# Rework of the token-embedding and first-QKV stretch of the stage order: copies of h for the second image, the split of the QKV low halves, and the projection-bias load

A Trainium2 kernel in raw Bass, reviewed for correctness before it was run.

## The reference

~~~python
import numpy as np
import jax
import jax.numpy as jnp
def _softmax(x, axis=-1):
    return jax.nn.softmax(x, axis=axis)
def _gelu(x):
    return jax.nn.gelu(x, approximate=True)
def _silu(x):
    return jax.nn.silu(x)
def _sigmoid(x):
    return jax.nn.sigmoid(x)
def _layernorm(x, axis=-1, eps=1e-05):
    m = jnp.mean(x, axis=axis, keepdims=True)
    v = jnp.var(x, axis=axis, keepdims=True)
    return (x - m) / jnp.sqrt(v + eps)
def _scatter_add(tgt, idx, src, axis=0):
    return tgt.at[idx].add(src)
def _segment_sum(src, seg, n):
    return jax.ops.segment_sum(src, seg, n)
kernel_name = 'mk_vit_tower_d1_tok_img768_r4_dde462'
def setup_inputs(seed: int=0):
    np.random.seed(seed)
    _w = jnp.asarray
    def _rec_inputs():
        import jax
        import jax.numpy as jnp
        _rk = jax.random.key(seed)
        x = -0.00040386 + 0.999972 * jax.random.normal(jax.random.fold_in(_rk, 1), (2, 3, 64, 64), jnp.float32)
        return x
    x = _rec_inputs()
    def _L0_tok_setup():
        import jax, jax.numpy as jnp
        import numpy as np
        PATCH = 4
        SHIFT = PATCH // 2
        EMBED = 192
        PATCH_DIM = 3 * 3 * PATCH * PATCH
        key = jax.random.key(seed)
        k1, k2 = jax.random.split(key)
        x = jax.random.normal(k1, (64, 3, 64, 64), dtype=jnp.float32)
        ln_gamma = jnp.ones((PATCH_DIM,), dtype=jnp.float32)
        ln_beta = jnp.zeros((PATCH_DIM,), dtype=jnp.float32)
        W = jax.random.normal(k2, (PATCH_DIM, EMBED), dtype=jnp.float32) * 0.02
        b = jnp.zeros((EMBED,), dtype=jnp.float32)
        return {'x': x, 'ln_gamma': ln_gamma, 'ln_beta': ln_beta, 'W': W, 'b': b}
    _L0_tok_all = _L0_tok_setup()
    _L0_tok_in = {k: v for k, v in _L0_tok_all.items() if k in ('ln_gamma', 'ln_beta', 'W', 'b')}
    del _L0_tok_all
    def _L0_attn_setup():
        import jax, jax.numpy as jnp
        import numpy as np
        B, S, D, H = (8, 256, 192, 12)
        HS = D // H
        key = jax.random.key(seed)
        k1, k2, k3 = jax.random.split(key, 3)
        x = jax.random.normal(k1, (B, S, D), dtype=jnp.float32)
        W_attn = jax.random.normal(k2, (D, 3 * H * HS), dtype=jnp.float32) * 0.02
        b_attn = jnp.zeros((3 * H * HS,), dtype=jnp.float32)
        W_proj = jax.random.normal(k3, (H * HS, D), dtype=jnp.float32) * 0.02
        b_proj = jnp.zeros((D,), dtype=jnp.float32)
        return {'x': x, 'W_attn': W_attn, 'b_attn': b_attn, 'W_proj': W_proj, 'b_proj': b_proj}
    _L0_attn_all = _L0_attn_setup()
    _L0_attn_in = {k: v for k, v in _L0_attn_all.items() if k in ('W_attn', 'b_attn', 'W_proj', 'b_proj')}
    del _L0_attn_all
    def _L0_ffn_setup():
        import jax, jax.numpy as jnp
        import numpy as np
        DIM = 192
        HIDDEN = 192
        NUM_EXPERTS = 4
        B, S = (16, 512)
        key = jax.random.key(seed)
        ks = jax.random.split(key, 7)
        sd = 1.0 / np.sqrt(DIM)
        sh = 1.0 / np.sqrt(HIDDEN)
        return {'x': jax.random.normal(ks[0], (B, S, DIM), dtype=jnp.float32), 'router_w': jax.random.uniform(ks[1], (DIM, NUM_EXPERTS), jnp.float32, -sd, sd), 'router_b': jax.random.uniform(ks[2], (NUM_EXPERTS,), jnp.float32, -sd, sd), 'w1': jax.random.uniform(ks[3], (NUM_EXPERTS, DIM, HIDDEN), jnp.float32, -sd, sd), 'b1': jax.random.uniform(ks[4], (NUM_EXPERTS, HIDDEN), jnp.float32, -sd, sd), 'w2': jax.random.uniform(ks[5], (NUM_EXPERTS, HIDDEN, DIM), jnp.float32, -sd, sd), 'b2': jax.random.uniform(ks[6], (NUM_EXPERTS, DIM), jnp.float32, -sd, sd)}
    _L0_ffn_all = _L0_ffn_setup()
    _L0_ffn_in = {k: v for k, v in _L0_ffn_all.items() if k in ('router_w', 'router_b', 'w1', 'b1', 'w2', 'b2')}
    del _L0_ffn_all
    return {'x': x, 'L0_tok_ln_gamma': _L0_tok_in['ln_gamma'], 'L0_tok_ln_beta': _L0_tok_in['ln_beta'], 'L0_tok_W': _L0_tok_in['W'], 'L0_tok_b': _L0_tok_in['b'], 'L0_attn_W_attn': _L0_attn_in['W_attn'], 'L0_attn_b_attn': _L0_attn_in['b_attn'], 'L0_attn_W_proj': _L0_attn_in['W_proj'], 'L0_attn_b_proj': _L0_attn_in['b_proj'], 'L0_ffn_router_w': _L0_ffn_in['router_w'], 'L0_ffn_router_b': _L0_ffn_in['router_b'], 'L0_ffn_w1': _L0_ffn_in['w1'], 'L0_ffn_b1': _L0_ffn_in['b1'], 'L0_ffn_w2': _L0_ffn_in['w2'], 'L0_ffn_b2': _L0_ffn_in['b2']}
def reference(x, L0_tok_ln_gamma, L0_tok_ln_beta, L0_tok_W, L0_tok_b, L0_attn_W_attn, L0_attn_b_attn, L0_attn_W_proj, L0_attn_b_proj, L0_ffn_router_w, L0_ffn_router_b, L0_ffn_w1, L0_ffn_b1, L0_ffn_w2, L0_ffn_b2):
    import jax
    import jax.numpy as jnp
    def _L0_tok_ref(x, ln_gamma, ln_beta, W, b):
        import jax, jax.numpy as jnp
        import numpy as np
        PATCH = 4
        SHIFT = PATCH // 2
        EMBED = 192
        PATCH_DIM = 3 * 3 * PATCH * PATCH
        s = SHIFT
        p = PATCH
        xp = jnp.pad(x, ((0, 0), (0, 0), (s, s), (s, s)))
        x_up = xp[..., :-2 * s, s:-s]
        x_left = xp[..., s:-s, :-2 * s]
        out = jnp.concatenate([x, x_up, x_left], axis=1)
        B, C, H, Wd = out.shape
        h, w = (H // p, Wd // p)
        out = out.reshape(B, C, h, p, w, p).transpose(0, 2, 4, 3, 5, 1).reshape(B, h * w, p * p * C)
        mu = jnp.mean(out, axis=-1, keepdims=True)
        var = jnp.var(out, axis=-1, keepdims=True)
        out = (out - mu) * jax.lax.rsqrt(var + 1e-05) * ln_gamma + ln_beta
        return out @ W + b
    def _L0_attn_ref(x, W_attn, b_attn, W_proj, b_proj):
        import jax, jax.numpy as jnp
        import numpy as np
        B, S, D, H = (8, 256, 192, 12)
        HS = D // H
        b, s, d = x.shape
        qkv = (x @ W_attn + b_attn).reshape(b, s, 3, H, HS)
        q, k, v = (qkv[:, :, 0], qkv[:, :, 1], qkv[:, :, 2])
        scale = jnp.sqrt(jnp.asarray(HS, dtype=x.dtype))
        scores = jnp.einsum('bqhd,bkhd->bhqk', q, k) / scale
        causal = jnp.tril(jnp.ones((s, s), dtype=bool))
        scores = jnp.where(causal, scores, -jnp.inf)
        attn = jax.nn.softmax(scores, axis=-1)
        out = jnp.einsum('bhqk,bkhd->bqhd', attn, v).reshape(b, s, H * HS)
        return out @ W_proj + b_proj
    def _L0_ffn_ref(x, router_w, router_b, w1, b1, w2, b2):
        import jax, jax.numpy as jnp
        import numpy as np
        DIM = 192
        HIDDEN = 192
        NUM_EXPERTS = 4
        B, S = (16, 512)
        logits = jnp.einsum('bsd,de->bse', x, router_w) + router_b
        probs = jax.nn.softmax(logits, axis=-1)
        idx = jnp.argmax(probs, axis=-1)
        dispatch = jax.nn.one_hot(idx, NUM_EXPERTS, dtype=x.dtype)
        h = jnp.einsum('bsd,edh->besh', x, w1) + b1[None, :, None, :]
        h = jax.nn.gelu(h, approximate=False)
        y = jnp.einsum('besh,ehd->besd', h, w2) + b2[None, :, None, :]
        out = jnp.einsum('besd,bse->bsd', y, dispatch)
        out = out + x
        return out
    h = _L0_tok_ref(x, L0_tok_ln_gamma, L0_tok_ln_beta, L0_tok_W, L0_tok_b)
    h = h + _L0_attn_ref(_layernorm(h, axis=-1), L0_attn_W_attn, L0_attn_b_attn, L0_attn_W_proj, L0_attn_b_proj)
    h = h + _L0_ffn_ref(_layernorm(h, axis=-1), L0_ffn_router_w, L0_ffn_router_b, L0_ffn_w1, L0_ffn_b1, L0_ffn_w2, L0_ffn_b2)
    return h
_drawn_inputs = setup_inputs
def setup_inputs(seed=0):
    import zlib
    import numpy as np
    out = dict(_drawn_inputs(seed))
    spreads = {'L0_tok_ln_gamma': (1.0, 0.2),
     'L0_tok_ln_beta': (0.0, 0.1),
     'L0_tok_b': (0.0, 0.1),
     'L0_attn_b_attn': (0.0, 0.1),
     'L0_attn_b_proj': (0.0, 0.1)}
    factors = {'L0_ffn_b1': 4.78}
    for name, (base, spread) in spreads.items():
        noise = np.random.default_rng([zlib.crc32(name.encode()), seed]).standard_normal(out[name].shape)
        drawn = base * np.exp(spread * noise) if base else spread * noise
        out[name] = jnp.asarray(drawn.astype(out[name].dtype))
    for name, factor in factors.items():
        out[name] = (out[name] * factor).astype(out[name].dtype)
    return out
~~~

## The kernel before

This version passed the check below.

Parts that the change does not touch are left out, as marked.

~~~python
import concourse.bass as bass
from concourse import mybir
from contextlib import ExitStack
def vit_tower(nc, x, tok_gamma, tok_beta, tok_w, tok_b, w_attn, b_attn, w_proj, b_proj,
              router_w, router_b, w1, b1, w2, b2, out):
    fp32 = mybir.dt.float32
    fp32r = mybir.dt.float32r
    bf16 = mybir.dt.bfloat16
    ALU = mybir.AluOpType
    ACT = mybir.ActivationFunctionType
    AX = mybir.AxisListType
    P = 128
    B, C, IMG, _ = x.shape
    PATCH = 4
    SHIFT = PATCH // 2
    G = IMG // PATCH
    ROWS = C * PATCH
    KINDS = 3
    FK = ROWS * PATCH
    F = KINDS * FK
    FB = F - P
    D = tok_w.shape[1]
    DB = D - P
    S = G * G
    TPB = S // P
    NT = B * TPB
    TOK = B * S
    H = 12
    HS = D // H
    HG = 4
    NG = H // HG
    UNITS = B * NG
    PAIRS = H // 2
    SLOT = 4 * HS
    NE, HID = router_w.shape[1], w1.shape[2]
    NH = NE * HID
    HC = NH // P
    TOK_EPS = 1e-5
    EPS = 1e-5
    SCALE = float(HS) ** -0.5
    MASKED = -1e30
    START = (36,)
    FILL = {"tok_t": (0, 2, 0, 0), "tok": (0, 13, 0, 0), "x2_t": (0, 2)}
    STEADY = {("max_t", 0): (("pv", 0), 4),
              ("qkv", 3): (("pv", 0), 4), ("scores", 2): (("pv", 0), 4)}
    OFF = float(2 ** 30)
    ctx = ExitStack()
    with ctx:
        def sb(name, shape, dt=fp32):
            return ctx.enter_context(nc.sbuf_tensor(name, shape, dt))
        def sem(name):
            return ctx.enter_context(nc.semaphore(name))
# ... lines 53 to 55 left out
        patches = sb("patches", [B * G, G, F])
        tokens = sb("tokens", [P, NT, F])
        tokw_a = sb("tokw_a", [P, D])
        tokw_b = sb("tokw_b", [FB + 1, D])
# ... lines 60 to 75 left out
        projw = sb("projw", [P, NG, TPB, D])
        projb = sb("projb", [P, D])
        w2_sb = sb("w2_sb", [P, HC, D])
        b2_sb = sb("b2_sb", [NE, D])
# ... lines 80 to 93 left out
        first_wins = sb("first_wins", [P, TPB, NE])
        stats = sb("stats", [P, NT, 6])
        mv = sb("mv", [P, NT, 2])
        var_eps = sb("var_eps", [P, NT])
        rstd = sb("rstd", [P, NT])
        xn = sb("xn", [P, NT, D])
        xs = sb("xs", [P, NT, 2, D], fp32r)
        xt = sb("xt", [P, 3, TOK], fp32r)
        ft_a = sb("ft_a", [P, TOK])
        ft_b = sb("ft_b", [FB + 1, TOK])
        h = sb("h", [P, NT, D])
        halves = sb("halves", [P, 2, 2 * H, 4, HS], fp32r)
        qk_t = sb("qk_t", [P, NG, 4, TOK], fp32r)
        v_aug = sb("v_aug", [P, NT, 2 * H + 1, HS])
        neg_max = sb("neg_max", [P, 2, TPB, HG])
        max_parts = sb("max_parts", [P, 2, TPB, 2, HG], bf16)
        max_t = sb("max_t", [2 * HG, 2, S], bf16)
        probs = sb("probs", [P, 2, HG * (S + P)])
        recip = sb("recip", [P, 2, P])
        ctx_t = sb("ctx_t", [P, B, NG, P])
        best = sb("best", [P, NT])
        tie = sb("tie", [P, NT, NE])
        onehot = sb("onehot", [P, NT, NE])
        onehot_t = sb("onehot_t", [NE, TOK], fp32r)
        others_t = sb("others_t", [NE + 2, TOK], fp32r)
        hidden = sb("hidden", [P, B, HC, S])
        skip = sb("skip", [P, NT, D])
        result = sb("result", [P, NT, D])
        big = [ctx.enter_context(nc.psum_tensor(f"big{i}", [P, 3 * 512], fp32)) for i in range(2)]
        small = [ctx.enter_context(nc.psum_tensor(f"small{i}", [P, 512], fp32)) for i in range(2)]
        ORDER = []
        ORDER += [(stage, int(n)) for stage, n in (use.split() for use in (
            "tok_t 0, tok_t 1, tok 0, tok 1, split 0, x2_t 0, x2_t 1, tok_t 2, tok_t 3, qkv 0, qkv 1, tok 2, tok 3,"
            "v 0, v 1, turn 0, split 1, turn 1,"
            "scores 0, x2_t 2, x2_t 3, qkv 2, v 2, max_t 0, weights 0, scores 1, expo 0, qkv 3, v 3, max_t 1, turn 2, scores 2, turn 3, pv 0, max_t 2, expo 1,"
            "scores 3, expo 2, pv 1, max_t 3, scores 4, expo 3, pv 2, max_t 4, scores 5, expo 4,"
            "proj 0, pv 3, max_t 5, expo 5, norm 0, split 2, pv 4, x3_t 0, pv 5, route 0, hidden 0, proj 1, more 0,"
            "onehot_t 0, more 1, mask 0, norm 1, split 3, y 0, x3_t 1, y 1, route 1, hidden 1, onehot_t 1,"
            "more 2, more 3, mask 1, y 2, y 3").split(","))]
        BIG = [use for use in ORDER if use[0] in ("qkv", "turn", "scores", "expo", "x3_t", "hidden")]
        def small_bank(use):
            if use[0] in ("tok_t", "tok", "x2_t", "y"):
                return use[1] % 2
            return int(use[0] == "pv" and use[1] < UNITS - 1 or use in (("route", 0), ("onehot_t", 0)))
        SMALL = [[use for use in ORDER if use not in BIG and use[0] not in ("v", "split", "weights", "norm", "more", "mask") and small_bank(use) == w]
                 for w in range(2)]
        def big_use(what):
            n = BIG.index(what)
            return n % 2, n // 2
        def small_use(what):
            w = 0 if what in SMALL[0] else 1
            return w, SMALL[w].index(what)
        img_in, up_in, zero_in = sem("img_in"), sem("up_in"), sem("zero_in")
        first_in = sem("first_in")
        pad_done = sem("pad_done")
        patches_done = sem("patches_done")
        tokens_in = [sem(f"tokens_in{t}") for t in range(NT)]
        tokw_in, qkvw_in, projw_in, rw_in = sem("tokw_in"), sem("qkvw_in"), sem("projw_in"), sem("rw_in")
        projb_in, h_biased = sem("projb_in"), sem("h_biased")
        w1_in, w2_in = sem("w1_in"), sem("w2_in")
        gb_in = sem("gb_in")
        consts = sem("consts")
        idents = sem("idents")
        ones_set = sem("ones_set")
        ftb_full, ftb_done = sem("ftb_full"), sem("ftb_done")
        stats_done, aggr_done = sem("stats_done"), sem("aggr_done")
        dve_step = sem("dve_step")
        pool_step = sem("pool_step")
        var_done = sem("var_done")
        rstd_done = sem("rstd_done")
        xn_done = sem("xn_done")
        ft_done, x2t_done, x3t_done = sem("ft_done"), sem("x2t_done"), sem("x3t_done")
        hi_done, lo_done = sem("hi_done"), sem("lo_done")
        turn_full = sem("turn_full")
        turned = [sem(f"turned{g}") for g in range(NG)]
# ... lines 169 to 189 left out
        small_full = [sem(f"small_full{i}") for i in range(2)]
        h_in, h_out, logit_in, max_done = sem("h_in"), sem("h_out"), sem("logit_in"), sem("max_done")
        warm_set, recip_done, proj_zero = sem("warm_set"), sem("recip_done"), sem("proj_zero")
        block = ctx.enter_context(nc.Block())
        def cols(t):
            return slice(P * t, P * t + P)
        def regroup(queue, t):
            i0 = B * (G // TPB) * (t % TPB) + t // TPB
            queue.dma_start(tokens[:, t, :],
                            patches[i0:i0 + B * (G // TPB) - 1:B, :, :]).then_inc(tokens_in[t], 16)
        def load_chunks(queue, dst, rows, done, blocks=1):
            for c, p0, r0, r1 in ((0, 0, 0, P), (1, 0, P, D), (1, DB, 0, DB), (2, 0, DB, D)):
                d = dst[p0:p0 + r1 - r0, c, :]
                if blocks > 1:
                    d = d.rearrange("d (e n) -> d e n", e=blocks)
                queue.dma_start(d, rows(slice(r0, r1))).then_inc(done, 16)
        @block.sync
        def _(sp):
            x_rows = x.rearrange("b c (i r) w -> b i c (r w)", r=PATCH)
            for b in range(B):
                sp.dma_start(img[b:B * G:B, :, :].rearrange("i (c r) w -> i c (r w)", c=C),
                             x_rows[b]).then_inc(img_in, 16)
            sp.dma_start(first_up[:, :, SHIFT:PATCH, :], x[:, :, 0:SHIFT, :]).then_inc(first_in, 16)
            planes = tok_w.rearrange("(q c) n -> c q n", c=F // 16)
            sp.dma_start(tokw_a[:], planes[0:P // 16]).then_inc(tokw_in, 16)
            sp.dma_start(tokw_b[0:FB, :], planes[P // 16:]).then_inc(tokw_in, 16)
            sp.wait_ge(patches_done, 4)
            for t in (0, 2):
                regroup(sp, t)
            sp.dma_start(tokw_b[FB:FB + 1, :], tok_b.rearrange("(a n) -> a n", a=1)).then_inc(tokw_in, 16)
            load_chunks(sp, qkvw, lambda r: w_attn[r], qkvw_in)
            sp.dma_start(projb[:], b_proj.rearrange("(a n) -> a n", a=1).to_broadcast([P, D])).then_inc(projb_in, 16)
            sp.wait_ge(bias_split, 1)
            for i in range(2):
                sp.dma_start(qkv_bias[i:i + 1, :].bitcast(fp32), bias_parts[:, i, 0:NB1].bitcast(fp32)).then_inc(bias_rows, 16)
                sp.dma_start(r_bias[i:i + 1, :].bitcast(fp32), bias_parts[0:NE, i, NB1 + NB2:].bitcast(fp32)).then_inc(bias_rows, 16)
            sp.wait_ge(proj_zero, 1)
            heads = w_proj.rearrange("(g j d) n -> j d g n", g=NG, j=HG)
            for j in range(HG):
                for i in range(TPB):
                    p0 = HS * (TPB * j + i)
                    sp.dma_start(projw[p0:p0 + HS, :, i, :], heads[j]).then_inc(projw_in, 16)
            load_chunks(sp, rw, lambda r: router_w[r], rw_in)
            w1_v = w1.rearrange("e d n -> d e n")
            load_chunks(sp, w1_sb, lambda r: w1_v[r], w1_in, NE)
            sp.dma_start(w2_sb[:], w2.rearrange("e n d -> (e n) d").rearrange("(c p) d -> p c d", p=P))\
                .then_inc(w2_in, 16)
            sp.dma_start(b2_sb[:], b2).then_inc(w2_in, 16)
            sp.wait_ge(hid_set, 1)
            for i in range(2):
                sp.dma_start(hid_rows[NE + i:NE + i + 1, :].bitcast(fp32),
                             bias_parts[:, i, NB1:NB1 + NB2].bitcast(fp32)).then_inc(hid_b1, 16)
            for t in range(NT):
                sp.wait_ge(result_done, t + 1)
                sp.dma_start(out[t // TPB, cols(t % TPB), :], result[:, t, :]).then_inc(out_done, 16)
            sp.wait_ge(out_done, 16 * NT)
        @block.gpsimd
        def _(pool):
            step = [0]
            def link(ins):
                step[0] += 1
                ins.then_inc(pool_step, 1)
                pool.wait_ge(pool_step, step[0])
            link(nc.gpsimd.memset(ident[:], 0.0))
            link(nc.gpsimd.affine_select(out=ident[:], in_=ident[:], compare_op=ALU.not_equal, fill=1.0,
                                         base=0, pattern=[[-1, P]], channel_multiplier=1))
            nc.gpsimd.tensor_copy(ident_b[:], ident[:]).then_inc(idents, 1)
# ... lines 257 to 263 left out
            pool.wait_ge(bias_zero, 1)
            with nc.allow_non_contiguous_dma(reason="small vectors"):
                pool.dma_start(bias_in[:, 0:NB1], b_attn.rearrange("(p c) -> p c", c=NB1)).then_inc(bias_loaded, 16)
                pool.dma_start(bias_in[:, NB1:NB1 + NB2],
# ... lines 268 to 293 left out
            def skips(b):
                pool.wait_ge(xn_done, 2 * NT + TPB * b + TPB)
                s = slice(TPB * b, TPB * b + TPB)
                nc.gpsimd.tensor_tensor(skip[:, s, :], h[:, s, :], xn[:, s, 0:D], ALU.add)\
                    .then_inc(skip_done, 1)
            def low_halves(lo, w, hi, c):
                return nc.gpsimd.tensor_tensor(lo[:, c, :], w[:, c, :], hi[:, c, :].bitcast(fp32), ALU.subtract)
            rstds(0)
            rstds(1)
            for stage, n in ORDER:
                if stage == "expo":
                    causal(n)
                if stage == "tok" and n % TPB == TPB - 1:
                    rstds(n // TPB)
                    if n < TPB:
# ... lines 309 to 317 left out
                if stage == "weights":
                    pool.wait_ge(projb_in, 16)
                    for b in range(B):
                        pool.wait_ge(xn_done, NT + TPB * b + TPB)
                        s = slice(TPB * b, TPB * b + TPB)
                        nc.gpsimd.tensor_tensor(h[:, s, :], h[:, s, :], projb[:].unsqueeze(1).to_broadcast([P, TPB, D]),
# ... lines 324 to 334 left out
        def _(act):
            def affine_in(n, vec):
                planes = vec.rearrange("(q c a) -> c q a", c=F // 16, a=1)
                with nc.allow_non_contiguous_dma(reason="a small vector"):
                    act.dma_start(gb_a[:, n:n + 1], planes[0:P // 16]).then_inc(gb_in, 16)
                    act.dma_start(gb_b[0:FB, n:n + 1], planes[P // 16:]).then_inc(gb_in, 16)
            for b in range(B):
                rows = x[b, :, SHIFT:IMG - SHIFT, :].rearrange("c (i r) w -> i c (r w)", r=PATCH)
                act.dma_start(img_up[B + b:B * G:B, :, :].rearrange("i (c r) w -> i c (r w)", c=C),
                              rows).then_inc(up_in, 16)
            affine_in(0, tok_gamma)
            act.wait_ge(patches_done, 4)
            regroup(act, 1)
            affine_in(1, tok_beta)
            act.wait_ge(warm_set, 1)
            nc.scalar.activation(first_act[:], warm[:, 0:1], ACT.Identity)
            def small_in(what):
                w, n = small_use(what)
                act.wait_ge(small_full[w], n + 1)
                return w
            def tok_turned(t):
                w = small_in(("tok_t", t))
                nc.scalar.activation(ft_a[:, cols(t)], small[w][:, 0:P], ACT.Identity, bias=gb_a[:, 1:2],
                                     scale=gb_a[:, 0:1]).then_inc(ft_done, 1)
            def turned_copy(t):
                w = small_in(("x2_t", t))
                nc.scalar.activation(xt[:, :, cols(t)], small[w][:, 0:3 * P].rearrange("p (c q) -> p c q", c=3),
                                     ACT.Copy).then_inc(x2t_done, 1)
            def x_high(n):
                for t in range(TPB * (n % B), TPB * (n % B) + TPB):
                    act.wait_ge(xn_done, NT * (1 + n // B) + t + 1)
                    nc.scalar.activation(xs[:, t, 0, :], xn[:, t, :], ACT.Copy).then_inc(xhi_done, 1)
            def split_high(t):
                a, n = big_use(("qkv", t))
                act.wait_ge(qk_full, t + 1)
                if t >= 2:
                    a2, n2 = big_use(("turn", t - 2))
                    act.wait_ge(big_full[a2], n2 + 1)
                q = big[a][:, 0:D].rearrange("p (n d) -> p n d", n=H)
                k = big[a][:, D:2 * D].rearrange("p (n d) -> p n d", n=H)
                nc.scalar.activation(halves[:, t % 2, 0:H, 0:2, :], q.unsqueeze(2).to_broadcast([P, H, 2, HS]),
                                     ACT.Copy).then_inc(hi_done, 1)
                nc.scalar.activation(halves[:, t % 2, H:2 * H, 0:4:2, :],
                                     k.unsqueeze(2).to_broadcast([P, H, 2, HS]), ACT.Copy).then_inc(hi_done, 1)
            def values_in(t):
                a, n = big_use(("qkv", t))
                act.wait_ge(big_full[a], n + 1)
                v = big[a][:, 512:512 + D].rearrange("p (n d) -> p n d", n=H)
                nc.scalar.activation(v_aug[:, t, 1:2 * H:2, :], v, ACT.Copy).then_inc(v_done, 1)
            def turned_halves(t):
                a, m = big_use(("turn", t))
                for g in (0, 2):
                    if g == 0:
                        act.wait_ge(turn_full, 2 * t + 1)
                    else:
                        act.wait_ge(big_full[a], m + 1)
                    nc.scalar.activation(qk_t[:, g, :, cols(t)],
                                         big[a][:, 512 * g:512 * g + 512].rearrange("p (n q) -> p n q", n=4),
                                         ACT.Copy).then_inc(turned[g], 1)
            def max_rows(u):
                w = small_in(("max_t", u))
                if u >= 2:
                    a, n = big_use(("expo", u - 2))
                    act.wait_ge(big_full[a], n + 1)
                src = small[w][0:2 * HG, 0:P].bitcast(bf16)
                nc.scalar.activation(max_t[:, u % 2, :], src, ACT.Copy).then_inc(maxt_done, 1)
            def exps(u):
                a, n = big_use(("expo", u))
                act.wait_ge(big_full[a], n + 1)
                if u >= 2:
                    w, m = small_use(("pv", u - 2))
                    act.wait_ge(small_full[w], m + 1)
                nc.scalar.activation(probs[:, u % 2, :], big[a][:, :], ACT.Exp, scale=SCALE).then_inc(exp_done, 1)
            def gelu(b):
                a, _ = big_use(("hidden", b))
                for c in range(0, HC, 2):
                    act.wait_ge(hidden_full, (HC * b + c) // 2 + 1)
                    nc.scalar.activation(hidden[:, b, c:c + 2, :],
                                         big[a][:, S * c:S * (c + 2)].rearrange("p (c q) -> p c q", c=2),
                                         ACT.Gelu).then_inc(hidden_done, 1)
            def qkvw_high(c):
                nc.scalar.activation(qkvw_hi[:, c, :], qkvw[:, c, :], ACT.Copy).then_inc(qkvw_hi_done, 1)
            act.wait_ge(gb_in, 16 * 4)
            act.wait_ge(ones_set, 2)
            for stage, n in ORDER:
                if stage == "tok_t":
                    tok_turned(n)
                if (stage, n) == ("tok_t", 1):
                    act.wait_ge(qkvw_in, 16 * 4)
                    qkvw_high(0)
                    qkvw_high(1)
                if stage == "weights":
                    act.wait_ge(rw_in, 16 * 4)
                    nc.scalar.activation(rw_hi[:], rw[:], ACT.Copy).then_inc(weights_hi, 1)
                    act.wait_ge(w2_in, 16 * 2)
                    nc.scalar.activation(b2_hi[:], b2_sb[:], ACT.Copy).then_inc(weights_hi, 1)
                    act.wait_ge(w1_in, 16 * 4)
                    for c in range(3):
                        nc.scalar.activation(w1_hi[:, c, :], w1_sb[:, c, :], ACT.Copy).then_inc(weights_hi, 1)
                if stage == "split":
                    x_high(n)
                if (stage, n) == ("split", 0):
                    qkvw_high(2)
                if stage == "x2_t":
                    turned_copy(n)
                if stage == "qkv":
                    split_high(n)
                if stage == "v":
                    values_in(n)
                if stage == "turn":
                    turned_halves(n)
                if stage == "max_t":
                    max_rows(n)
                if stage == "expo":
                    exps(n)
                if stage == "x3_t":
                    a, m = big_use(("x3_t", n))
                    act.wait_ge(big_full[a], m + 1)
                    for i in range(TPB):
                        nc.scalar.activation(xt[:, :, cols(TPB * n + i)],
                                             big[a][:, 512 * i:512 * i + 3 * P].rearrange("p (c q) -> p c q", c=3),
                                             ACT.Copy).then_inc(x3t_done, 1)
                if stage == "mask":
                    gelu(n)
        @block.vector
        def _(dve):
            step = [0]
            def link(ins):
                step[0] += 1
                ins.then_inc(dve_step, 1)
                dve.wait_ge(dve_step, step[0])
            def small_in(what):
                w, n = small_use(what)
                dve.wait_ge(small_full[w], n + 1)
                return w
# ... lines 470 to 496 left out
            def variances(b, eps):
                ts = range(TPB * b, TPB * b + TPB)
                stats_of[0] += TPB
                dve.wait_ge(stats_done, stats_of[0])
                for t in ts:
                    nc.vector.bn_aggr(mv[:, t, :], stats[:, t, :]).then_inc(aggr_done, 1)
                dve.wait_ge(aggr_done, stats_of[0])
                nc.vector.tensor_scalar(var_eps[:, ts[0]:ts[-1] + 1], mv[:, ts[0]:ts[-1] + 1, 1], eps, None,
                                        ALU.add).then_inc(var_done, 1)
            def normalise(src, b, width):
                n_rstd[0] += 1
                dve.wait_ge(rstd_done, n_rstd[0])
                for t in range(TPB * b, TPB * b + TPB):
                    nc.vector.tensor_scalar(xn[:, t, 0:width], src[:, t, :], mv[:, t, 0:1], rstd[:, t:t + 1],
                                            ALU.subtract, ALU.mult).then_inc(xn_done, 1)
            def split_low(t):
                a, _ = big_use(("qkv", t))
                dve.wait_ge(hi_done, 2 * t + 2)
                q = big[a][:, 0:D].rearrange("p (n d) -> p n d", n=H)
                k = big[a][:, D:2 * D].rearrange("p (n d) -> p n d", n=H)
                wide = [P, H, 2, HS]
                for x_, rows, slots in ((q, slice(0, H), slice(2, 4)), (k, slice(H, 2 * H), slice(1, 4, 2))):
                    nc.vector.tensor_tensor(
                        halves[:, t % 2, rows, slots, :], x_.unsqueeze(2).to_broadcast(wide),
                        halves[:, t % 2, rows, 0, :].bitcast(fp32).unsqueeze(2).to_broadcast(wide),
                        ALU.subtract).then_inc(lo_done, 1)
# ... lines 523 to 527 left out
            def maxima(u):
                a = big_in(("scores", u))
                if u >= 2:
                    w, n = small_use(("max_t", u - 2))
                    dve.wait_ge(small_full[w], n + 1)
                p = u % 2
# ... lines 534 to 543 left out
            def context(u):
                w = small_in(("pv", u))
                nc.vector.reciprocal(recip[:, u % 2, :], small[w][:, P:2 * P]).then_inc(recip_done, 1)
                dve.wait_ge(recip_done, u + 1)
                nc.vector.tensor_tensor(ctx_t[:, u // NG, u % NG, :], small[w][:, 0:P], recip[:, u % 2, :],
                                        ALU.mult).then_inc(pv_out, 1)
            def attention_out(b):
                w = small_in(("proj", b))
                dve.wait_ge(h_biased, b + 1)
                s = slice(TPB * b, TPB * b + TPB)
                nc.vector.tensor_tensor(h[:, s, :], small[w][:, 0:TPB * D].rearrange("p (t d) -> p t d", t=TPB),
                                        h[:, s, :], ALU.add).then_inc(h_out, 1)
                dve.wait_ge(h_out, b + 1)
                for t in (TPB * b, TPB * b + 1):
                    nc.vector.bn_stats(stats[:, t, :], h[:, t, :]).then_inc(stats_done, 1)
            def route(b):
                w = small_in(("route", b))
                s = slice(TPB * b, TPB * b + TPB)
                logit = small[w][:, 0:TPB * NE].rearrange("p (t e) -> p t e", t=TPB)
                top = best[:, s].unsqueeze(2).to_broadcast([P, TPB, NE])
                link(nc.vector.tensor_reduce(best[:, s], logit, AX.X, ALU.max))
                nc.vector.tensor_tensor(tie[:, s, :], logit, top, ALU.is_equal).then_inc(logit_in, 1)
# ... lines 566 to 570 left out
            def onehot_rows(b):
                w = small_in(("onehot_t", b))
                s = slice(S * b, S * b + S)
                dve.wait_ge(others_set, 1)
                nc.vector.tensor_scalar(others_t[0:NE, s], small[w][0:NE, 0:S], 1.0, None,
                                        ALU.subtract).then_inc(onehott_done, 1)
                nc.vector.tensor_copy(onehot_t[:, s], small[w][0:NE, 0:S]).then_inc(onehott_done, 1)
            def last_sum(t):
                w = small_in(("y", t))
                dve.wait_ge(skip_done, t // TPB + 1)
                nc.vector.tensor_tensor(result[:, t, :], small[w][:, 0:D], skip[:, t, :],
                                        ALU.add).then_inc(result_done, 1)
            nc.vector.memset(v_aug[:, :, 0:2 * H + 1:2, :], 0.0).then_inc(ones_set, 1)
            dve.wait_ge(bias_loaded, 16 * 3)
            nc.vector.tensor_copy(bias_parts[:, 0, :], bias_in[:]).then_inc(bias_hi, 1)
            dve.wait_ge(bias_hi, 1)
            nc.vector.tensor_tensor(bias_parts[:, 1, :], bias_in[:], bias_parts[:, 0, :].bitcast(fp32),
                                    ALU.subtract).then_inc(bias_split, 1)
            nc.vector.memset(ones_r[:].bitcast(fp32), 1.0).then_inc(ones_set, 1)
            def tok_turned(t):
                dve.wait_ge(gb_in, 16 * 4)
                dve.wait_ge(ones_set, 1)
                dve.wait_ge(ftb_full, t + 1)
                nc.vector.tensor_scalar(ft_b[0:FB, cols(t)], big[1][0:FB, 512 * (t % 2):512 * (t % 2) + P],
                                        gb_b[:, 0:1], gb_b[:, 1:2], ALU.mult, ALU.add).then_inc(ftb_done, 1)
            for b in range(B):
                for t in (TPB * b, TPB * b + 1):
                    dve.wait_ge(tokens_in[t], 16)
                    nc.vector.bn_stats(stats[:, t, :], tokens[:, t, :]).then_inc(stats_done, 1)
                variances(b, TOK_EPS)
                if b == 0:
                    normalise(tokens, b, F)
            for stage, n in ORDER:
                if stage == "tok":
                    w = small_in(("tok", n))
                    nc.vector.bn_stats(stats[:, n, :], small[w][:, 0:D]).then_inc(stats_done, 1)
                if stage == "proj":
                    attention_out(n)
                if stage == "tok" and n % TPB == TPB - 1:
                    variances(n // TPB, EPS)
                    for t in (n - 1, n):
                        w, _ = small_use(("tok", t))
                        nc.vector.tensor_copy(h[:, t, :], small[w][:, 0:D]).then_inc(h_in, 1)
                    dve.wait_ge(h_in, n + 1)
                    normalise(h, n // TPB, D)
                if stage == "proj":
                    variances(n, EPS)
                if stage == "tok_t":
                    tok_turned(n)
                if (stage, n) == ("tok_t", 1):
                    normalise(tokens, 1, F)
                if stage == "norm":
                    normalise(h, n, D)
                if stage == "split":
                    for t in range(TPB * (n % B), TPB * (n % B) + TPB):
                        dve.wait_ge(xhi_done, NT * (n // B) + t + 1)
                        nc.vector.tensor_tensor(xs[:, t, 1, :], xn[:, t, :], xs[:, t, 0, :].bitcast(fp32),
                                                ALU.subtract).then_inc(xlo_done, 1)
                    if n == 0:
                        dve.wait_ge(qkvw_hi_done, 2)
                        nc.vector.tensor_tensor(qkvw_lo[:, 1, :], qkvw[:, 1, :], qkvw_hi[:, 1, :].bitcast(fp32),
                                                ALU.subtract).then_inc(qkvw_lo_rest, 1)
                if (stage, n) == ("turn", 3):
                    nc.vector.memset(others_t[:].bitcast(fp32), 1.0).then_inc(others_set, 1)
                    dve.wait_ge(consts, 4)
                    nc.vector.tensor_copy(hid_rows[:], expert_rows[:]).then_inc(hid_set, 1)
                if stage == "qkv":
                    split_low(n)
                if stage == "turn":
                    turned_halves(n)
                if stage == "scores":
                    maxima(n)
                if stage == "pv":
                    context(n)
                if stage == "route":
                    route(n)
                if stage == "onehot_t":
                    onehot_rows(n)
                if stage == "y":
                    last_sum(n)
        @block.tensor
        def _(pe):
            def read_by(what):
                stage, n = what
                return {
                    "tok_t": (ft_done, n + 1), "tok": (h_in, n + 1), "x2_t": (x2t_done, n + 1),
                    "qkv": (lo_done, 2 * n + 2), "turn": (turned[0], n + 1),
                    "scores": (max_done, 2 * n + 2), "max_t": (maxt_done, n + 1),
                    "expo": (exp_done, n + 1), "pv": (pv_out, n + 1),
                    "proj": (h_out, n + 1),
                    "x3_t": (x3t_done, 2 * n + 2), "route": (logit_in, n + 1),
                    "onehot_t": (onehott_done, 2 * n + 2), "hidden": (hidden_done, HC // 2 * (n + 1)),
                    "y": (result_done, n + 1),
                }[stage]
            def ready(what):
                w, n = small_use(what)
                if n:
                    pe.wait_ge(*read_by(SMALL[w][n - 1]))
                return w
            def big_ready(what):
                a, n = big_use(what)
                if n:
                    last = BIG[2 * (n - 1) + a]
                    pe.wait_ge(*read_by(last))
                    if last[0] == "qkv":
                        pe.wait_ge(v_done, last[1] + 1)
                    if last[0] == "turn":
                        pe.wait_ge(turned[1], last[1] + 1)
                        pe.wait_ge(turned[2], last[1] + 1)
# ... lines 680 to 682 left out
            def turn_tokens(t):
                w = ready(("tok_t", t))
                nc.tensor.transpose(small[w][:, 0:P], xn[:, t, 0:P], ident[:]).then_inc(small_full[w], 1)
                if t >= 2:
                    pe.wait_ge(ftb_done, t - 1)
                nc.tensor.transpose(big[1][0:FB, 512 * (t % 2):512 * (t % 2) + P], xn[:, t, P:F], ident[:])\
                    .then_inc(ftb_full, 1)
            def turn_rows(o, t):
# ... lines 691 to 697 left out
            def rows_out(what, xa, xb, wa, wb, width):
                w = ready(what)
                t = what[1]
                mm(small[w][:, 0:width], xa[:, cols(t)], wa, stop=False)
                mm(small[w][:, 0:width], xb[:, cols(t)], wb, start=False).then_inc(small_full[w], 1)
            def qkv(t, o, c0, c1):
                a, _ = big_use(("qkv", t))
                mm(big[a][:, o:o + c1 - c0], ones_r[:], qkv_bias[:, c0:c1], stop=False)
                for n, (k, w) in enumerate(products(c0, c1, qkvw_hi, qkvw_lo)):
                    if t == 0 and n == 3:
                        pe.wait_ge(qkvw_lo_done, 1)
                        pe.wait_ge(qkvw_lo_rest, 1)
                    last = mm(big[a][:, o:o + c1 - c0], xt[:, k, cols(t)], w, start=False, stop=(n == 4))
                return last
            def turn_halves(t):
                a = big_ready(("turn", t))
                pe.wait_ge(lo_done, 2 * t + 2)
                pe.wait_ge(hi_done, 2 * t + 2)
# ... lines 716 to 724 left out
            def qk(hd, which, b, c0, c1):
                r = SLOT * (hd % 2)
                return qk_t[r:r + SLOT, hd // HG, 2 * which + hd % HG // 2, S * b + c0:S * b + c1]
            def scores(u):
                a = big_ready(("scores", u))
                b, g = u // NG, u % NG
# ... lines 731 to 835 left out
            for stage, n in ORDER:
# ... lines 837 to 851 left out
                if stage == "x2_t":
                    w = ready(("x2_t", n))
                    pe.wait_ge(xlo_done, n + 1)
                    turn_rows(small[w], n).then_inc(small_full[w], 1)
                    if n < TPB:
                        keep_warm(FILL["x2_t"][n])
                if stage == "qkv":
# ... lines 859 to 861 left out
                    if n == 1:
                        pe.wait_ge(ftb_done, NT)
                    pe.wait_ge(x2t_done, n + 1)
                    qkv(n, 0, 0, 2 * D).then_inc(qk_full, 1)
                if stage == "v":
                    a, _ = big_use(("qkv", n))
                    qkv(n, 512, 2 * D, 3 * D).then_inc(big_full[a], 1)
                if stage == "turn":
                    turn_halves(n)
# ... lines 871 to 883 left out
                if stage == "x3_t":
                    a = big_ready(("x3_t", n))
                    pe.wait_ge(xlo_done, NT + TPB * (n + 1))
                    turn_rows(big[a], TPB * n)
                    turn_rows(big[a][:, 512:], TPB * n + 1).then_inc(big_full[a], 1)
# ... lines 889 to 923 left out
_INS = ['x', 'L0_tok_ln_gamma', 'L0_tok_ln_beta', 'L0_tok_W', 'L0_tok_b', 'L0_attn_W_attn', 'L0_attn_b_attn',
        'L0_attn_W_proj', 'L0_attn_b_proj', 'L0_ffn_router_w', 'L0_ffn_router_b', 'L0_ffn_w1', 'L0_ffn_b1',
        'L0_ffn_w2', 'L0_ffn_b2']
def kernel(**inputs):
# ... lines 928 to 933 left out
    for name in _INS:
        a = _np.ascontiguousarray(inputs[name])
        arrays[f"in_{name}_dram"] = a
        args.append(nc.dram_tensor(f"in_{name}_dram", a.shape, _mybir.dt.from_np(a.dtype), kind="ExternalInput").ap())
    out = nc.dram_tensor("out_dram", (2, 256, 192), _mybir.dt.float32, kind="ExternalOutput").ap()
# ... lines 939 to 942 left out
~~~

## The change

The change shortens the stretch between the first QKV product and the first attention scores. Token tiles 2 and 3 are embedded straight after `qkv 0`, and their copy from PSUM into `h` moves to the scalar engine, so that the vector engine keeps only the statistics and the normalisation. New stages `low` and `xn` let the vector engine place `split_low` and the second image's `normalise` separately from `qkv` and `tok`. The projection-bias load goes behind the small bias rows that the first QKV product needs sooner.

~~~diff
--- before.py
+++ after.py
@@ -122,11 +122,11 @@
         big = [ctx.enter_context(nc.psum_tensor(f"big{i}", [P, 3 * 512], fp32)) for i in range(2)]
         small = [ctx.enter_context(nc.psum_tensor(f"small{i}", [P, 512], fp32)) for i in range(2)]
         ORDER = []
         ORDER += [(stage, int(n)) for stage, n in (use.split() for use in (
-            "tok_t 0, tok_t 1, tok 0, tok 1, split 0, x2_t 0, x2_t 1, tok_t 2, tok_t 3, qkv 0, qkv 1, tok 2, tok 3,"
-            "v 0, v 1, turn 0, split 1, turn 1,"
-            "scores 0, x2_t 2, x2_t 3, qkv 2, v 2, max_t 0, weights 0, scores 1, expo 0, qkv 3, v 3, max_t 1, turn 2, scores 2, turn 3, pv 0, max_t 2, expo 1,"
+            "tok_t 0, tok_t 1, tok 0, tok 1, split 0, x2_t 0, x2_t 1, tok_t 2, tok_t 3, qkv 0, tok 2, tok 3, low 0, xn 1, qkv 1, v 0, low 1,"
+            "v 1, turn 0, turn 1, split 1,"
+            "scores 0, x2_t 2, x2_t 3, qkv 2, low 2, v 2, max_t 0, weights 0, scores 1, expo 0, qkv 3, low 3, v 3, max_t 1, turn 2, scores 2, turn 3, pv 0, max_t 2, expo 1,"
             "scores 3, expo 2, pv 1, max_t 3, scores 4, expo 3, pv 2, max_t 4, scores 5, expo 4,"
             "proj 0, pv 3, max_t 5, expo 5, norm 0, split 2, pv 4, x3_t 0, pv 5, route 0, hidden 0, proj 1, more 0,"
             "onehot_t 0, more 1, mask 0, norm 1, split 3, y 0, x3_t 1, y 1, route 1, hidden 1, onehot_t 1,"
             "more 2, more 3, mask 1, y 2, y 3").split(","))]
@@ -134,9 +134,9 @@
         def small_bank(use):
             if use[0] in ("tok_t", "tok", "x2_t", "y"):
                 return use[1] % 2
             return int(use[0] == "pv" and use[1] < UNITS - 1 or use in (("route", 0), ("onehot_t", 0)))
-        SMALL = [[use for use in ORDER if use not in BIG and use[0] not in ("v", "split", "weights", "norm", "more", "mask") and small_bank(use) == w]
+        SMALL = [[use for use in ORDER if use not in BIG and use[0] not in ("v", "low", "xn", "split", "weights", "norm", "more", "mask") and small_bank(use) == w]
                  for w in range(2)]
         def big_use(what):
             n = BIG.index(what)
             return n % 2, n // 2
@@ -217,13 +217,13 @@
             for t in (0, 2):
                 regroup(sp, t)
             sp.dma_start(tokw_b[FB:FB + 1, :], tok_b.rearrange("(a n) -> a n", a=1)).then_inc(tokw_in, 16)
             load_chunks(sp, qkvw, lambda r: w_attn[r], qkvw_in)
-            sp.dma_start(projb[:], b_proj.rearrange("(a n) -> a n", a=1).to_broadcast([P, D])).then_inc(projb_in, 16)
             sp.wait_ge(bias_split, 1)
             for i in range(2):
                 sp.dma_start(qkv_bias[i:i + 1, :].bitcast(fp32), bias_parts[:, i, 0:NB1].bitcast(fp32)).then_inc(bias_rows, 16)
                 sp.dma_start(r_bias[i:i + 1, :].bitcast(fp32), bias_parts[0:NE, i, NB1 + NB2:].bitcast(fp32)).then_inc(bias_rows, 16)
+            sp.dma_start(projb[:], b_proj.rearrange("(a n) -> a n", a=1).to_broadcast([P, D])).then_inc(projb_in, 16)
             sp.wait_ge(proj_zero, 1)
             heads = w_proj.rearrange("(g j d) n -> j d g n", g=NG, j=HG)
             for j in range(HG):
                 for i in range(TPB):
@@ -434,8 +434,12 @@
                 if stage == "split":
                     x_high(n)
                 if (stage, n) == ("split", 0):
                     qkvw_high(2)
+                if stage == "tok" and n >= TPB:
+                    w = small_in(("tok", n))
+                    act.wait_ge(stats_done, NT + n + 1)
+                    nc.scalar.activation(h[:, n, :], small[w][:, 0:D], ACT.Copy).then_inc(h_in, 1)
                 if stage == "x2_t":
                     turned_copy(n)
                 if stage == "qkv":
                     split_high(n)
@@ -607,13 +611,17 @@
                 if stage == "proj":
                     attention_out(n)
                 if stage == "tok" and n % TPB == TPB - 1:
                     variances(n // TPB, EPS)
-                    for t in (n - 1, n):
-                        w, _ = small_use(("tok", t))
-                        nc.vector.tensor_copy(h[:, t, :], small[w][:, 0:D]).then_inc(h_in, 1)
-                    dve.wait_ge(h_in, n + 1)
-                    normalise(h, n // TPB, D)
+                    if n < TPB:
+                        for t in (n - 1, n):
+                            w, _ = small_use(("tok", t))
+                            nc.vector.tensor_copy(h[:, t, :], small[w][:, 0:D]).then_inc(h_in, 1)
+                        dve.wait_ge(h_in, n + 1)
+                        normalise(h, 0, D)
+                if stage == "xn":
+                    dve.wait_ge(h_in, TPB * (n + 1))
+                    normalise(h, n, D)
                 if stage == "proj":
                     variances(n, EPS)
                 if stage == "tok_t":
                     tok_turned(n)
@@ -633,9 +641,9 @@
                 if (stage, n) == ("turn", 3):
                     nc.vector.memset(others_t[:].bitcast(fp32), 1.0).then_inc(others_set, 1)
                     dve.wait_ge(consts, 4)
                     nc.vector.tensor_copy(hid_rows[:], expert_rows[:]).then_inc(hid_set, 1)
-                if stage == "qkv":
+                if stage == "low":
                     split_low(n)
                 if stage == "turn":
                     turned_halves(n)
                 if stage == "scores":
~~~

## The check

The check is the build for the chip, then a run in the instruction-level simulator with its race detector on. The run must end, and the outputs must be finite and agree with the reference within bounds. The ways it can end:

A. it passes
B. a data race: two accesses to the same memory (SBUF, PSUM or DRAM) that nothing orders, a PSUM bank conflict among them
C. a semaphore race: a wait that different increments can meet, or an increment or clear that is not ordered with a wait and can change what the wait sees
D. deadlock or hang: instructions wait on each other for ever, whether the build finds the cycle, the simulator stops, or the run times out
E. NaN or inf turns up in an output or on the way
F. wrong values: finite, but they differ from the reference by more than the check allows
G. a read of memory that was never written or still holds another tile's data, or an access out of bounds
H. the build refuses the kernel: no space, an operand or instruction that the hardware rules do not allow, or a check of the builder such as low-precision accumulation
I. the chip stops the program with an error

## The review, before the run

With these shapes B=2, TPB=2, NT=4, and there are four token tiles.

**Bank tables.** `BIG` picks stages by name. Its sequence stays qkv 0, qkv 1, turn 0, turn 1, scores 0, qkv 2, and so on. `SMALL` excludes the new names through `"low", "xn"`. Bank 0 still runs tok_t 0, tok 0, x2_t 0, tok_t 2, tok 2, x2_t 2. All `big_use` and `small_use` counts are unchanged.

**`h_in`, now raised by two engines (least trust).** The vector engine raises it to 1 and 2 for tiles 0 and 1. The scalar engine raises it to 3 and 4.
- The scalar copy first waits `act.wait_ge(stats_done, NT + n + 1)`, which is 7 for tile 2 and 8 for tile 3.
- `stats_done` is 4 after the token statistics, 5 and 6 after tok 0 and 1, and 7 and 8 after tok 2 and 3.
- The vector engine issues the seventh `bn_stats` only after `dve.wait_ge(h_in, n + 1)` has seen 2. Neither scalar increment can therefore stand in for a vector one.
- The `xn 1` wait is TPB*2 = 4, exactly the total.

**PSUM banks of tok 2 and tok 3.** `bn_stats` (vector) and the copy (scalar) read the same bank. The Trainium skill's PSUM page counts two engines reading one bank and quadrant together as a collision. The `stats_done` wait separates them. While the scalar engine copies `small[0]`, the vector engine may read `small[1]`, which is another bank. The tensor engine refills for x2_t 2 and 3 on `(h_in, n + 1)` = 3 and 4. The scalar increments come after both readers, so those waits cover both.

**`h`, tiles 2 and 3.** The scalar engine writes them, and the vector engine normalises after `h_in` ≥ 4. The Pool engine adds `projb` in place after `xn_done` ≥ 8, which follows that normalisation. The chain is complete.

**`xn`, tiles 2 and 3.** The overwrite in `xn 1` comes after the vector engine waited for tok 3's `small_full`. That result follows the transposes that read the old tokens. `mv` is covered by the `aggr_done` wait, and `rstd` by the fourth `rstd_done`; the order of normalise calls is unchanged.

**`split_low`.** It still waits `hi_done` ≥ 2t+2. For t=0 and t=1 it reads bank 0 of `big[0]` or `big[1]`, while `values_in` reads bank 1. The turn stage overwrites only after `lo_done` and `v_done`. For t=2 and t=3, `low` follows `qkv` with no vector work between, as before.

**`big[1]` borrowed by the token transposes.** `qkv 1` still waits `ftb_done` ≥ NT. The vector engine's tok_t 2 and 3 precede everything that moved.

**Deadlock.**
- Tensor: qkv 0, tok 2, tok 3, qkv 1, v 0, v 1, turn 0, turn 1.
- Scalar: split_high 0, copies 2 and 3, split_high 1, values 0 and 1, turns, x_high 1.
- Vector: stats 2 and 3, variances, low 0, xn 1, low 1, turns, split 1.

Tok 2 needs `ft_done` 3, which is raised before split_high 0. Low 0 needs `hi_done` 2, which is raised before the copies. The copies need only statistics issued before low 0. Xn 1 needs the copies and Pool's `rstds(1)`, which follows var_done. x2_t 2 needs `xlo_done` 3 from split 1, and split 1 needs `xn_done` 7 and 8. Every edge points backwards, so there is no cycle.

**`projb` load.** It now follows `sp.wait_ge(bias_split, 1)`. That wait depends on bias loads and early vector work, not on Pool's `weights` stage, where `projb_in` is awaited.

**Operands and numerics.** The copy is fp32 PSUM to fp32 SBUF through `ACT.Copy`, full width D, with the same values as the vector copy. Every write still precedes its reader.

The remaining doubt is the omitted Pool and tensor lines. The order within the small uses and within the big uses is kept, and Pool's visible stage sequence is the same.

Chances: A 90, B 3, C 2, D 2, E 0.5, F 1, G 0.5, H 0.5, I 0.5.

Forecast: A.

## The result

The version passed the check.

## An earlier try

An earlier version of this change failed with a data race:

~~~text
PsumBankConflict: PSUM bank conflict (core 0): Activation READ(small0) and the earlier DVE READ(small0) both use PSUM bank 6, partitions 0-31, and nothing orders them: the earlier instruction is DVE instruction #44 and engine Activation is only synchronized with DVE instructions through #42. Two engines may not access one 2048-byte PSUM bank within the same 32-partition quadrant at the same time, reads included and whether or not their bytes overlap (here partitions 0-127 on DVE and 0-127 on Activation): the bank is one single-ported RAM per partition and the hardware does not arbitrate. On trn2 the NEFF runs to completion and NRT reports TRAINIUM_NC_ERROR_TYPE_PSUM_COLLISION (NRT_EXEC_COMPLETED_WITH_ERR, code 1004), a colliding read can return corrupted data and a colliding Activation or DVE write is mostly dropped; measured for every pairing of a PE write, an Activation read or write and a DVE read or write in one block, clean across quadrants and across banks. Order the two with a semaphore wait, or put them on different banks. (neuron-cc's scheduler fences such pairs, in a pass concourse does not run; Tile serializes the accesses to each PSUM bank.)
[cut]
~~~

From that version to this one:

~~~diff
--- before.py
+++ after.py
@@ -431,18 +431,19 @@
                     act.wait_ge(w1_in, 16 * 4)
                     for c in range(3):
                         nc.scalar.activation(w1_hi[:, c, :], w1_sb[:, c, :], ACT.Copy).then_inc(weights_hi, 1)
                 if stage == "split":
                     x_high(n)
                 if (stage, n) == ("split", 0):
                     qkvw_high(2)
                 if stage == "tok" and n >= TPB:
                     w = small_in(("tok", n))
+                    act.wait_ge(stats_done, NT + n + 1)
                     nc.scalar.activation(h[:, n, :], small[w][:, 0:D], ACT.Copy).then_inc(h_in, 1)
                 if stage == "x2_t":
                     turned_copy(n)
                 if stage == "qkv":
                     split_high(n)
                 if stage == "v":
                     values_in(n)
                 if stage == "turn":
                     turned_halves(n)
~~~

## Which parts matter

Each of these was run through the same check:

- the change without its part at lines 221 to 221 (from `sp.dma_start(projb[:], b_proj.rearrange("(a n) -> a n", a=1).to_broadc`) of the kernel before: failed with a data race ("RaceCondition: Single-core race (core 0) / WRITE(projb) without proper synchronization with prior op WRITE(projb) that updates projb_in to 16, but this WRITE only waited on projb_in >= 0. Both are SDMA packets (numbered per (queue, engine) ring, over the whole run, in the order their producers registered them): prior is packets on HWDGE queue of SP (qSPDynamicHW) engines 0,1,2,3,4,5,6,7,8,9,10,11,12,13,14,15 (#12 on engine 0); current is packets on HWDGE queue of SP (qSPDynamicHW) engines 0,1,2,3,4,5,6,7,8,9,10,11,12,13,14,15 (#17 on engine 0): same ring")
- the change without its part at lines 226 to 226 (from `sp.wait_ge(proj_zero, 1)`) of the kernel before: deadlocked ("DeadlockException: Deadlock detected! / simulate(): machine quiescent with 42 timeline(s) still parked — deadlock: /   core 0 I-161: parked on SemWait { wait: SyncWait { sync_type: semaphore, id: 114, ant_name: Some("projb_in"), wait_mode: sem_ge_imm, wait_value: Some(16), wait_reg: None }, receive_overhead_ns: 8 }")
- the change without its part at lines 611 to 637 (from `for t in (n - 1, n):`) of the kernel before: failed with a data race ("PsumBankConflict: PSUM bank conflict (core 0): DVE READ(small0) and the earlier Activation READ(small0) both use PSUM bank 6, partitions 0-31, and nothing orders them: the earlier instruction is Activation instruction #22 and engine DVE is only synchronized with Activation instructions through #21. Two engines may not access one 2048-byte PSUM bank within the same 32-partition quadrant at the same time, reads included and whether or not their bytes overlap (here partitions 0-127 on Activation and 0-127 on DVE): the bank is one single-ported RAM per parti")

## Why

**One PSUM bank, two readers.** The version splits each second-image token tile between two engines. The vector engine takes statistics with `nc.vector.bn_stats(stats[:, n, :], small[w][:, 0:D])`, and the scalar engine copies the same columns to `h`. Both could start as soon as `small_full` rises. What orders them is `act.wait_ge(stats_done, NT + n + 1)`.

The earlier try differed only by the absence of that line. It failed with "Activation READ(small0) and the earlier DVE READ(small0) both use PSUM bank 6, partitions 0-31, and nothing orders them". Two reads are enough, as the message and the Trainium skill's PSUM page both say.

**The count.** `stats_done` reaches 4 after the four token statistics. It reaches 5 and 6 after tok 0 and tok 1, then 7 and 8 after tok 2 and tok 3. The wait asks for 7 and 8, so each copy follows the statistics of its own tile. A wait of `NT + n` would be met one tile early and would reopen the conflict; that was not run.

**The vector copy had to go as well.** The new `if n < TPB:` keeps the vector `tensor_copy` to the first image. With the vector-side part of the change left out, the vector engine still copied every tile. The run then failed with "DVE READ(small0) and the earlier Activation READ(small0)". The scalar wait orders the scalar copy after the statistics. It does nothing for a later vector read of the same bank.

**Refill of the bank.** The tensor engine reuses a bank after `"tok": (h_in, n + 1)`. For tiles 2 and 3, `h_in` is now raised by the scalar copy. That copy has itself waited for the statistics, so one semaphore stands for both readers. An `h_in` raised by a copy that had not waited for the statistics would not.

**`h_in` from two engines.** The vector engine brings it to 2 and waits for 2 before it issues the seventh `bn_stats`. The scalar increments need that seventh, so the values 1 to 4 arrive in one order only. The `xn` stage waits `dve.wait_ge(h_in, TPB * (n + 1))`, which is 4, before it reads `h` for tiles 2 and 3.

**Late low halves.** `split_low` runs at `low`, which for tiles 0 and 1 is later in the vector order than before; for tiles 2 and 3 `low` directly follows `qkv`. It keeps `dve.wait_ge(hi_done, 2 * t + 2)`. The turn stage on the tensor engine still waits `pe.wait_ge(lo_done, 2 * t + 2)`, so moving the stage can delay the consumer but does not unorder it.

**Stage names.** `low` and `xn` use no small bank. They are in the exclusion tuple of `SMALL`, so `small_use` counts stay as they were. Without that they would have entered `SMALL[0]` as uses. `read_by` has no visible entry for them. This was not run.

**One `projb` load.** The move is a deletion and an insertion that must go together. With the old line kept, two loads write `projb` and the run failed with "WRITE(projb) without proper synchronization with prior op WRITE(projb)", although both sit on the "same ring". With the new line left out, no visible line raises `projb_in`. The simulator deadlocked with a timeline parked on `projb_in` at 16; `pool.wait_ge(projb_in, 16)` is the visible wait on that semaphore.

**Not settled.** No run removes the `h_in` wait in `xn` by itself, the new names in `SMALL`, or the new place of `split 1`; the run without the vector-side part drops the whole `xn` branch. Whether the new order is faster is not shown.

## On a chip

No run on a chip is shown. The PSUM page says the chip does not arbitrate two engines on one bank and quadrant, and that an increment attached to an engine instruction fires on its completion; the `stats_done` and `h_in` increments are attached that way in the code. The gain in time remains open, and nothing shown measures it.

## The review in hindsight

The forecast was right. The deciding step was "The `stats_done` wait separates them", together with the count of 7 for tile 2 and 8 for tile 3. The earlier try, which lacked only that wait, failed at exactly that place. The review also treated two reads of one bank as a conflict, which both bank-conflict messages confirm.

The ranking could have been better. It named "`h_in`, now raised by two engines (least trust)", yet no run shown fails on `h_in`. Both shown bank conflicts are between the scalar and vector reads of `small0`. The order of the scalar copy and the statistics hung on one new line, so it deserved the first place.

The `projb` paragraph checked that the load could still be reached. It did not say that the load must occur exactly once, which the two runs with half of the move left out show to matter.

## What to carry to other kernels

When a copy out of PSUM moves to another engine, list every engine that still reads or writes that bank and order them pairwise, reads against reads included. Take the duty off the old engine in the same change, and let the semaphore that frees the bank be raised only after all its readers. When a DMA is moved, check that its old line is gone and its new one present: two loads into the same bytes of one buffer with no wait between them race even on one ring, and none leaves the waiter parked.
